# A change to a kernel

A Trainium2 kernel in raw Bass. Each change is traced through the code before it is run; then its result is given, and at the end why.

## The inputs

From the reference program:

~~~python
kernel_name = 'mk_vit_tower_d1_tok_img2048_r4_d8a93a'
~~~

The reference program's inputs, by name, type and shape:

~~~text
x: float32 [64, 64, 64, 2]
L0_tok_A: float32 [64, 64, 64, 2]
L0_tok_B: float32 [64, 64, 2]
L0_tok_log_dt: float32 [64, 1]
L0_attn_Wq: float32 [2048, 512]
L0_attn_Wk: float32 [2048, 512]
L0_attn_Wv: float32 [2048, 512]
L0_attn_Wo: float32 [512, 2048]
L0_ffn_Wg: float32 [512, 8]
L0_ffn_bg: float32 [8]
L0_ffn_Wgate: float32 [6, 512, 256]
L0_ffn_bgate: float32 [6, 256]
L0_ffn_Wup: float32 [6, 512, 256]
L0_ffn_bup: float32 [6, 256]
L0_ffn_Wdown: float32 [6, 256, 512]
L0_ffn_bdown: float32 [6, 512]
L0_ffn_Ws_up: float32 [512, 512]
L0_ffn_bs_up: float32 [512]
L0_ffn_Ws_down: float32 [512, 512]
L0_ffn_bs_down: float32 [512]
~~~

## The kernel

This version passes the check below. Parts that the changes do not touch are left out, as marked.

~~~python
from contextlib import ExitStack
import numpy as np
import concourse.bass as bass
from concourse import mybir
f32 = mybir.dt.float32
f32r = mybir.dt.float32r
ALU = mybir.AluOpType
ACT = mybir.ActivationFunctionType
AX = mybir.AxisListType.X
P = 128
HD, NS, SEQ, CH = 64, 64, 512, 64
QH, GH = 16, 4
NQ, NG = HD // QH, QH // GH
INV = 10
DBL = 8
XC = 2 ** DBL
D, NHEAD, DH = 512, 16, 128
KC = D // P
TOK = CH * HD
HALVES = 2
TH = TOK // HALVES
TG = 512
NTG, TPG = TH // TG, TG // P
NT = TH // P
T = HD
NEXP, TOPK, HID = 8, 6, 256
NSH = 2
HC = HID // P
ITEMS = NHEAD + TOPK + NSH
SCALE = float(DH) ** -0.5
MASKED = -1e30
EPS = 1e-5
WCOLS = 2 * KC * HID + HC * D
ACOLS = 3 * KC * DH + D
SCOLS = KC * HID + HC * D
class Steps:
    def __init__(self, names):
        self.at = {n: i + 1 for i, n in enumerate(names)}
        self.n = len(names)
    def after(self, q, *name):
        return q * self.n + self.at[name]
# ... lines 42 to 50 stand in the diff
        if k < INV - 1:
            act += [("N", k, g) for g in G]
    dve += [("P", g) for g in G]
    act += [("P", g) for g in G]
    pe += [("T", 0, g) for g in G] + [("b", g) for g in G]
    dve += [("T", 0, g) for g in G]
    dve += [(x, g) for g in G for x in ("b+", "b")]
    for j in range(DBL):
        pe += [("K", j, g) for g in G]
        dve += [("K", j, g) for g in G]
        act += [(x, j, g) for g in G for x in ("K", "X")]
        if j < DBL - 1:
# ... lines 63 to 69 stand in the diff
    PE, DV, AC = ssm_steps()
# ... lines 71 to 76 stand in the diff
        return m["bank"][g][:, :]
    def bank_b(g):
        return m["bank"][NG + g][:, :]
    def a4(g, cols):
        return bank_a(g)[:, 0:GH * cols].rearrange("p (h c) -> p h c", h=GH)
    def b4(g, cols):
        return bank_b(g)[:, 0:GH * cols].rearrange("p (h c) -> p h c", h=GH)
    def heads(q):
        return bass.ds(q * QH, QH)
# ... lines 86 to 95 stand in the diff
        with e.Fori(1, NQ) as q:
            for k in range(3):
# ... lines 98 to 109 stand in the diff
            for k in range(2 * NG):
                e.wait_ge(s["rows_out"][k], 16 * (q + 1))
                e.sem_inc(s["turn_sp"], 1)
            e.sem_inc(s["outb_free"], 1)
    def vector(e):
        v = nc.vector
# ... lines 116 to 137 stand in the diff
                            ALU.subtract).then_inc(s["link"], 1)
            for g in range(NG):
                e.wait_ge(s["pe"], PE.after(q, "G", g))
                v.tensor_copy(SR[:, grp(g), 0:64], a4(g, 128)[:, :, 0:64]).then_inc(s["dve"], 1)
            for g in range(NG):
                e.wait_ge(s["act"], AC.after(q, "G", g))
                v.tensor_reduce(m["rowsum"][:, grp(g)], SR[:, grp(g), 0:128], axis=AX, op=ALU.add,
                                apply_absolute_value=True).then_inc(s["dve"], 1)
            e.wait_ge(s["norm_ready"], q + 1)
            v.reciprocal(m["alpha"][:, :], m["norm"][:, :]).then_inc(s["link"], 1)
            e.wait_ge(s["link"], links * q + 4)
            for g in range(NG):
                by_alpha = m["alpha"][:, grp(g)].unsqueeze(2)
                v.tensor_tensor(SR[:, grp(g), 0:128], SR[:, grp(g), 0:128], by_alpha.to_broadcast([P, GH, 128]),
                                ALU.mult).then_inc(s["link"], 1)
                e.wait_ge(s["link"], links * q + 5 + g)
                v.tensor_tensor(SR[:, grp(g), 0:128], m["ident"][:, :].unsqueeze(1).to_broadcast([P, GH, 128]),
                                SR[:, grp(g), 0:128], ALU.subtract).then_inc(s["dve"], 1)
                v.tensor_tensor(SR[:, grp(g), 128:192], m["tmp"][:, grp(g), :], by_alpha.to_broadcast([P, GH, 64]),
                                ALU.mult).then_inc(s["dve"], 1)
            for k in range(INV):
                for g in range(NG):
                    e.wait_ge(s["pe"], PE.after(q, "N", k, g))
                    if k == INV - 1:
                        v.tensor_tensor(SR[:, grp(g), 128:192], SR[:, grp(g), 128:192],
                                        a4(g, 128)[:, :, 64:128], ALU.add).then_inc(s["dve"], 1)
                    else:
                        v.tensor_copy(SR[:, grp(g), 0:64], a4(g, 128)[:, :, 0:64]).then_inc(s["dve"], 1)
                        v.tensor_tensor(SR[:, grp(g), 128:192], SR[:, grp(g), 128:192],
                                        a4(g, 128)[:, :, 64:128], ALU.add).then_inc(s["dve"], 1)
            for g in range(NG):
                e.wait_ge(s["dve"], DV.after(q, "N", INV - 1, g))
                v.scalar_tensor_tensor(SR[:, grp(g), 0:64], SR[:, grp(g), 128:192], 2.0,
                                       eye.to_broadcast([P, GH, 64]), ALU.mult, ALU.subtract).then_inc(s["dve"], 1)
            def transposed(j, g):
                e.wait_ge(s["pe"], PE.after(q, "T", j, g))
                v.tensor_copy(ET[:, grp(g), :], b4(g, 128)).then_inc(s["dve"], 1)
            for g in range(NG):
                transposed(0, g)
            for g in range(NG):
                e.wait_ge(s["pe"], PE.after(q, "b", g))
                v.tensor_tensor(SR[:, grp(g), 128:129], m["b_all"][:, bass.ds(q * QH + g * GH, GH)].unsqueeze(2),
                                a4(g, 128)[:, :, 0:1], ALU.add).then_inc(s["dve"], 1)
                e.wait_ge(s["dve"], DV.after(q, "b+", g))
                v.tensor_tensor(SR[:, grp(g), 128:129], SR[:, grp(g), 128:129], half_dt(q, 1, GH, g * GH),
                                ALU.mult).then_inc(s["dve"], 1)
            for j in range(DBL):
                for g in range(NG):
                    e.wait_ge(s["pe"], PE.after(q, "K", j, g))
                    v.tensor_copy(SR[:, grp(g), 0:64], a4(g, 128)[:, :, 0:64]).then_inc(s["dve"], 1)
                if j < DBL - 1:
                    for g in range(NG):
                        transposed(j + 1, g)
# ... lines 191 to 214 stand in the diff
            beside_inverse(q)
            for k in range(INV - 1):
                for g in range(NG):
                    e.wait_ge(s["dve"], DV.after(q, "S", k, g))
                    rotate(SR[:, grp(g), :]).then_inc(s["act"], 1)
            for g in range(NG):
                e.wait_ge(s["dve"], DV.after(q, "P", g))
                rotate(SR[:, grp(g), :]).then_inc(s["act"], 1)
            for j in range(DBL):
                n = 2 ** j
                for g in range(NG):
                    e.wait_ge(s["dve"], DV.after(q, "K", j, g))
                    rotate(SR[:, grp(g), :]).then_inc(s["act"], 1)
                    if n < 64:
                        c.activation(SR[:, grp(g), 128 + n:128 + 2 * n], a4(g, 128)[:, :, 64:64 + n],
                                     ACT.Copy).then_inc(s["act"], 1)
                    elif n == 64:
                        c.activation(m["xk"][:, grp(g), 0:n], SR[:, grp(g), 128:192], ACT.Copy)
                        c.activation(m["xk"][:, grp(g), n:2 * n], a4(g, 128)[:, :, 64:128], ACT.Copy).then_inc(s["act"], 1)
                    else:
                        c.activation(m["xk"][:, grp(g), n:2 * n], b4(g, n), ACT.Copy).then_inc(s["act"], 1)
# ... lines 236 to 241 stand in the diff
                c.activation(m["outb"][:, g * GH + 2:g * GH + 4, :],
                             bank_b(g).rearrange("p (h c) -> p h c", h=2), ACT.Copy).then_inc(s["act"], 1)
    def gpsimd(e, beside_inverse):
        with e.Fori(0, NQ) as q:
            e.wait_ge(s["dve"], DV.after(q, "rowsum", NG - 1))
            e.sem_inc(s["turn_pool"], 1)
            nc.gpsimd.partition_all_reduce(m["norm"][:, :], m["rowsum"][:, :], P,
                                           bass.bass_isa.ReduceOp.max).then_inc(s["norm_ready"], 1)
            beside_inverse(q)
    def tensor(e):
        mm = nc.tensor.matmul
        def s_and_third(h):
# ... lines 254 to 260 stand in the diff
                last.then_inc(s["pe"], 1)
            for k in range(INV):
                for g in range(NG):
                    if k == 0:
                        e.wait_ge(s["dve"], DV.after(q, "Q", g))
                    else:
                        e.wait_ge(s["dve"], DV.after(q, "N", k - 1, g))
                        e.wait_ge(s["act"], AC.after(q, "N", k - 1, g))
                    for i in range(GH):
                        h = g * GH + i
                        last = mm(a4(g, 128)[:, i, :], SR[:, h, 0:128], s_and_third(h), start=True, stop=True)
                    last.then_inc(s["pe"], 1)
            def transpose(j, g):
                if j == 0:
                    e.wait_ge(s["act"], AC.after(q, "P", g))
                else:
                    e.wait_ge(s["dve"], DV.after(q, "K", j - 1, g))
                    e.wait_ge(s["act"], AC.after(q, "X", j - 1, g))
                for i in range(GH):
                    last = nc.tensor.transpose(b4(g, 128)[:, i, :], SR[:, g * GH + i, 0:128], m["ident"][:, :])
                last.then_inc(s["pe"], 1)
            for g in range(NG):
                transpose(0, g)
            e.wait_ge(s["small_in"][1], 16)
            for g in range(NG):
                e.wait_ge(s["dve"], DV.after(q, "T", 0, g))
                for i in range(GH):
                    h = g * GH + i
                    last = mm(a4(g, 128)[:, i, :], ET[:, h, :], m["b_all"][:, bass.ds(q * QH + h, P)],
                              start=True, stop=True)
                last.then_inc(s["pe"], 1)
            for j in range(DBL):
                n = 2 ** j
                for g in range(NG):
                    e.wait_ge(s["dve"], DV.after(q, "b", g) if j == 0 else DV.after(q, "T", j, g))
                    for i in range(GH):
                        h = g * GH + i
                        if n <= 64:
                            last = mm(a4(g, 128)[:, i, :], ET[:, h, :], s_and_third(h), start=True, stop=True)
                        else:
                            mm(a4(g, 128)[:, i, :], ET[:, h, :], SR[:, h, 0:128], start=True, stop=True)
                            last = mm(b4(g, n)[:, i, :], ET[:, h, :], m["xk"][:, h, 0:n], start=True, stop=True)
                    last.then_inc(s["pe"], 1)
                if j < DBL - 1:
                    for g in range(NG):
                        transpose(j + 1, g)
            e.wait_ge(s["dve"], DV.after(q, "C"))
            for g in range(NG):
                e.wait_ge(s["act"], AC.after(q, "X", DBL - 1, g))
                for i in range(GH):
                    h = g * GH + i
                    last = mm(a4(g, 128)[:, i, :], SR[:, h, 0:128], m["cy"][:, h, :], start=True, stop=True)
                last.then_inc(s["pe"], 1)
            for g in range(NG):
                e.wait_ge(s["act"], AC.after(q, "Y", g))
                for i in range(GH):
                    h = g * GH + i
                    bank = bank_a(g) if i < 2 else bank_b(g)
# ... lines 319 to 322 left out
def token_program(nc, ins, hbuf, wscr, out, m, s):
# ... lines 324 to 337 left out
    def w_hid(k, which, j):
        at = (which * KC + k) * HID + j * P
        return slice(at, at + P)
    def w_down(j, shared):
        at = (1 if shared else 2) * KC * HID + j * D
        return slice(at, at + D)
# ... lines 344 to 347 left out
    def split_hi(dst, src):
        return nc.scalar.activation(dst, src, ACT.Copy)
    def split_lo(dst, src, hi):
        return nc.vector.tensor_tensor(dst, src, hi.bitcast(f32), ALU.subtract)
# ... lines 352 to 354 left out
    def item_hi(e, n, par, cols, k):
# ... lines 356 to 358 left out
        nc.scalar.activation(m["whi"][:, par, a:b], m["raw"][:, a:b], ACT.Copy).then_inc(s["w_hi"], 1)
    def item_lo(e, n, par, cols, bias, between=()):
        for k, (a, b) in enumerate(pieces(cols)):
            e.wait_ge(s["w_hi"], 3 * n + k + 1)
            last = nc.gpsimd.tensor_tensor(m["wlo"][:, par, a:b], m["raw"][:, a:b],
                                           m["whi"][:, par, a:b].bitcast(f32), ALU.subtract)
# ... lines 365 to 375 left out
    def dve_stats(e, hf, phase, tg):
# ... lines 377 to 379 left out
        else:
            e.wait_ge(s["o_added"], 4 * (hf * (HU + VU) + HU - NTG + tg + 1) + 4)
# ... lines 382 to 385 left out
        e.sem_inc(s["turn_dve"], 1)
# ... lines 387 to 389 left out
    def dve_normalise(e, hf, phase, tg, i):
        g = norm_group(hf, phase, tg)
        if i == 0:
            e.wait_ge(s["ln_rstd"], g + 1)
            e.sem_inc(s["turn_dve"], 1)
        e.wait_ge(s["xn_turned"], g * TPG + i + 1)
        e.sem_inc(s["turn_dve"], 1)
        nc.vector.tensor_scalar(m["xn"][:, i % 2, :], m["acc"][:, tg * TPG + i, :], m["mean_var"][:, i, 0:1],
                                m["rstd"][:, i:i + 1], ALU.subtract, ALU.mult).then_inc(s["xn_ready"], 1)
    def dve_norm(e, hf, phase, tg, i):
# ... lines 400 to 402 left out
        split_lo(m["xlo"][:, :, cols], pairs(norm_bank(phase, tg, i)), m["xhi"][:, :, cols]).then_inc(s["x_split"], 1)
# ... lines 404 to 416 left out
    def pool_norm(e, hf, phase, tg):
        p, g = nc.gpsimd, norm_group(hf, phase, tg)
        e.wait_ge(s["ln_aggr"], g + 1)
        e.sem_inc(s["turn_pool"], 1)
# ... lines 421 to 426 left out
    def pe_norm(e, hf, phase, tg, i):
        tile = norm_group(hf, phase, tg) * TPG + i
        e.wait_ge(s["xn_ready"], tile + 1)
        e.wait_ge(s["x_split"], tile + 1)
# ... lines 431 to 433 left out
    def pe_gate(e, hf, tg):
        e.wait_ge(s["x_split"], (norm_group(hf, 1, tg) + 1) * TPG + 2)
# ... lines 436 to 439 left out
    def act_gate(e, hf, tg):
        e.wait_ge(s["gate_done"], hf * NTG + tg + 1)
        nc.scalar.activation(m["gate_t"][0:NEXP, :], BO0[0:NEXP, :], ACT.Copy).then_inc(s["gate_copied"], 1)
    def pe_turn_gate(e, hf, tg):
        e.wait_ge(s["gate_copied"], hf * NTG + tg + 1)
        e.sem_inc(s["turn_pe"], 1)
# ... lines 446 to 449 left out
    def norms_beside(step):
        inside = {("start", 0): (0, 1), ("first", 0): (0, 2), ("first", 1): (0, 3)}
        inside.update({("last", 5 + tg): (1, tg) for tg in range(3)})
        after = {("start", 0): (0, 2), ("first", 0): (0, 3)}
        after.update({("last", 4 + tg): (1, tg) for tg in range(NTG)})
        return inside.get(step), after.get(step)
    def pe_project(e, which, bank, free, done, u, n, hf, tg, par):
        if which == 1:
            e.wait_ge(s["w_ready"], n + 1)
            e.wait_ge(s["x_split"], hf * 2 * NT + (tg + 1) * TPG + 2)
# ... lines 460 to 464 left out
        last.then_inc(done, 1)
    def pe_scores(e, u):
        e.wait_ge(s["q_ready"], u + 2)
        e.wait_ge(s["k_ready"], u + 2)
        e.wait_ge(s["s_read"], u + 1)
# ... lines 470 to 478 left out
    def pe_turn_p(e, u, w):
        e.wait_ge(s["p_ready"], u + 1)
        e.wait_ge(s["o_added"], 4 * w + 3)
# ... lines 482 to 484 left out
    def pe_mix(e, u, w):
        e.wait_ge(s["pt_ready"], u + 1)
        e.wait_ge(s["v_ready"], u + 2)
        e.wait_ge(s["o_added"], 4 * w + 4)
# ... lines 489 to 492 left out
    def pe_out(e, u, w, par):
        e.wait_ge(s["y_split"], u + 1)
        for i in range(TPG):
            e.wait_ge(s["o_added"], 4 * w + i + 1)
# ... lines 497 to 506 left out
    def pe_attention(e, hf):
        def step(where, pair, k):
            first, last = where == "start", where == "last" and k == 2 * NTG - 1
            beside, _ = norms_beside((where, k))
            at = pair * 2 * NTG + k
            u, w = hf * HU + at, hf * (HU + VU) + at
# ... lines 513 to 538 left out
            if beside:
                pe_norm(e, hf, *beside, 2)
                pe_norm(e, hf, *beside, 3)
                e.wait_ge(s["x_split"], norm_group(hf, *beside) * TPG + 4)
# ... lines 543 to 548 left out
        with e.Fori(1, NHEAD // 2 - 1) as pair:
# ... lines 550 to 553 left out
    def act_attention(e, hf):
        def step(where, pair, k):
# ... lines 556 to 560 left out
            if not first:
                e.wait_ge(s["p_turned"], u + 1)
                nc.scalar.activation(m["pt"][:, :], BT, ACT.Copy).then_inc(s["pt_ready"], 1)
# ... lines 564 to 568 left out
            if not last:
                e.wait_ge(s["q_done"], nxt + 1)
                nc.scalar.activation(m["qt"][:, :], BQ, ACT.Copy).then_inc(s["q_ready"], 1)
# ... lines 572 to 577 left out
            if not last:
                e.wait_ge(s["row_sub"], nxt + 1)
                nc.scalar.activation(m["sm"][:, :, :], m["sm"][:, :, :], ACT.Exp).then_inc(s["p_exp"], 1)
                e.wait_ge(s["v_done"], nxt + 1)
                nc.scalar.activation(m["vt"][:, :], BV, ACT.Copy).then_inc(s["vt_copied"], 1)
# ... lines 583 to 587 left out
        with e.Fori(1, NHEAD // 2 - 1) as pair:
# ... lines 589 to 592 left out
    def add_output(e, w, tg, i):
        t = tg * TPG + i
        e.wait_ge(s["o_done"], 4 * w + i + 2)
        nc.vector.tensor_tensor(m["acc"][:, t, :], m["acc"][:, t, :], BO[i], ALU.add).then_inc(s["o_added"], 1)
    def dve_attention(e, hf):
        v = nc.vector
        rows = (slice(0, T), slice(T, P))
        def step(where, pair, k):
            first, last = where == "start", where == "last" and k == 2 * NTG - 1
            beside, after = norms_beside((where, k))
            at = pair * 2 * NTG + k
            u, w = hf * HU + at, hf * (HU + VU) + at
# ... lines 605 to 617 left out
            if not last:
                e.wait_ge(s["s_done"], nxt + 1)
                for r in rows:
                    got = v.scalar_tensor_tensor(m["sm"][r, :, :], pairs(BS)[r, :, r], SCALE,
                                                 m["mask"][r, :].unsqueeze(1).to_broadcast([T, TPG, T]),
                                                 ALU.mult, ALU.add)
                got.then_inc(s["s_read"], 1)
                e.wait_ge(s["s_read"], nxt + 2)
                v.tensor_reduce(m["rmax"][:, :], m["sm"][:, :, :], axis=AX, op=ALU.max).then_inc(s["row_max"], 1)
                e.wait_ge(s["row_max"], nxt + 1)
                v.tensor_tensor(m["sm"][:, :, :], m["sm"][:, :, :], m["rmax"][:, :].unsqueeze(2).to_broadcast([P, TPG, T]),
                                ALU.subtract).then_inc(s["row_sub"], 1)
# ... lines 630 to 634 left out
            if not last:
# ... lines 636 to 642 left out
                for r in rows:
                    got = v.tensor_tensor(m["prob"][r, :, r], m["sm"][r, :, :],
                                          m["rinv"][r, :].unsqueeze(2).to_broadcast([T, TPG, T]), ALU.mult)
# ... lines 646 to 655 left out
            if after:
                dve_stats(e, hf, *after)
# ... lines 658 to 661 left out
        with e.Fori(1, NHEAD // 2 - 1) as pair:
# ... lines 663 to 667 left out
    def dve_route(e, hf, part):
# ... lines 669 to 671 left out
        def link(op):
# ... lines 673 to 679 left out
        link(v.tensor_tensor(m["before"][:, :, :, :], by_j, by_e, ALU.is_gt))
        link(v.tensor_tensor(m["ties"][:, :, :, :], by_j, by_e, ALU.is_equal))
        link(v.tensor_tensor(m["ties"][:, :, :, :], m["ties"][:, :, :, :],
                             m["tri"][:, :, :].unsqueeze(1).to_broadcast([P, RT, NEXP, NEXP]), ALU.mult))
        link(v.tensor_tensor(m["before"][:, :, :, :], m["before"][:, :, :, :], m["ties"][:, :, :, :], ALU.add))
        link(v.tensor_reduce(m["keep"][:, tiles, :], m["before"][:, :, :, :], axis=AX, op=ALU.add))
        link(v.tensor_scalar(m["keep"][:, tiles, :], m["keep"][:, tiles, :], TOPK - 0.5, None, ALU.is_lt))
        link(v.tensor_reduce(m["gmax"][:, tiles], gate, axis=AX, op=ALU.max))
        link(v.tensor_tensor(gate, gate, m["gmax"][:, tiles].unsqueeze(2).to_broadcast([P, RT, NEXP]), ALU.subtract))
        e.wait_ge(s["gate_exp"], hf * 2 + part + 1)
        link(v.tensor_tensor(gate, gate, m["keep"][:, tiles, :], ALU.mult))
        link(v.tensor_reduce(m["gmax"][:, tiles], gate, axis=AX, op=ALU.add))
        link(v.reciprocal(m["gmax"][:, tiles], m["gmax"][:, tiles]))
        link(v.tensor_tensor(m["w8"][:, tiles, 0:TOPK], gate[:, :, 0:TOPK],
                             m["gmax"][:, tiles].unsqueeze(2).to_broadcast([P, RT, TOPK]), ALU.mult))
        link(v.tensor_copy(m["w8hi"][:, tiles, :], m["w8"][:, tiles, :]))
        e.wait_ge(s["w_turned"], hf * NTG + 2 * part + 1)
        link(v.tensor_copy(m["ws"][:, :, 0:NEXP], m["w8hi"][:, tiles, :].bitcast(f32)))
        link(v.tensor_tensor(m["ws"][:, :, 32:32 + NEXP], m["w8"][:, tiles, :], m["w8hi"][:, tiles, :].bitcast(f32), ALU.subtract))
        link(v.tensor_copy(m["ws"][:, :, 64:64 + NEXP], m["w8hi"][:, tiles, :].bitcast(f32)))
        link(v.tensor_copy(m["ws"][:, :, 96:96 + NEXP], m["w8"][:, tiles, :]))
        assert made[0] == ROUTE_END
    ROUTE_SUB, ROUTE_END = 8, 17
    def act_gate_exp(e, hf, part):
        tiles = slice(part * RT, (part + 1) * RT)
        e.wait_ge(s["route"], (hf * 2 + part) * ROUTE_END + ROUTE_SUB)
        nc.scalar.activation(m["gate"][:, tiles, :], m["gate"][:, tiles, :], ACT.Exp).then_inc(s["gate_exp"], 1)
    def act_weights(e, hf, tg):
# ... lines 708 to 710 left out
        nc.scalar.activation(m["w3t"][:, group_cols(tg)], BR[tg % 2], ACT.Copy)
        nc.scalar.activation(m["w8t"][96:128, tg % 2, :], BR[tg % 2][96:128, :], ACT.Copy).then_inc(s["wt_ready"], 1)
    def pe_turn_weights(e, hf, part):
        e.wait_ge(s["route"], (hf * 2 + part + 1) * ROUTE_END)
        for tg in (2 * part, 2 * part + 1):
            if part:
                e.wait_ge(s["wt_ready"], hf * NTG + tg - 1)
            else:
                e.sem_inc(s["turn_pe"], 1)
# ... lines 720 to 722 left out
    def pe_hidden(e, v, r, n, hf, tg, par, shared, chunks=range(HC)):
        e.wait_ge(s["w_ready"], n + 1)
        e.wait_ge(s["x_split"], hf * 2 * NT + NT + (tg + 1) * TPG + 2)
        for j in chunks:
            for which, bank, done in ((0, BG[j], s["g_done"]), (1, BU[j], s["u_done"])):
                if which and shared:
                    continue
                if which:
                    e.wait_ge(s["u_used"], 2 * r + j + 1)
# ... lines 732 to 737 left out
                last.then_inc(done, 1)
    def pe_down(e, v, w, k8, par, shared, bias=False):
        slot = k8 % 2
        e.wait_ge(s["hid_split"], 2 * v + 4)
        for i in range(TPG):
            e.wait_ge(s["o_added"], 4 * w + i + 1)
# ... lines 744 to 751 left out
    def pe_experts(e, hf):
        v0, w0, r0, n0 = hf * VU, hf * (HU + VU) + HU, hf * TOPK * NTG, hf * ITEMS + NHEAD
        def step(at, item, k, shared, next_shared, norm=False, last=False):
            if not last:
                pe_hidden(e, v0 + at + 1, r0 + at + 1, n0 + item + (1 if k % NTG == NTG - 1 else 0), hf,
# ... lines 757 to 760 left out
            pe_down(e, v0 + at, w0 + at, k, k // NTG, shared, bias=shared and k >= NTG)
# ... lines 762 to 764 left out
        with e.Fori(0, 2) as pair:
# ... lines 766 to 771 left out
    def act_experts(e, hf):
        v0, r0, n0 = hf * VU, hf * TOPK * NTG, hf * ITEMS + NHEAD
        def hidden(at, k, shared):
            silu(at, k)
            split(at, k, shared)
        def silu(at, k):
            par, v = k // NTG, v0 + at
            for j in range(HC):
                e.wait_ge(s["g_done"], 2 * v + j + 1)
                e.wait_ge(s["hid_split"], 2 * v + j + 1)
                nc.scalar.activation(m["sg"][:, j, :], BG[j], ACT.Silu,
                                     bias=m["ebias"][:, par, j:j + 1]).then_inc(s["g_used"], 1)
        def split(at, k, shared):
            slot, v, r = k % 2, v0 + at, r0 + at
# ... lines 786 to 791 left out
        def step(at, item, k, next_shared, cols, norm=False, last=False):
            if not last:
                hidden(at + 1, (k + 1) % 8, next_shared)
# ... lines 795 to 803 left out
        with e.Fori(0, 2) as pair:
# ... lines 805 to 810 left out
    def dve_experts(e, hf):
        vec = nc.vector
        v0, w0, r0 = hf * VU, hf * (HU + VU) + HU, hf * TOPK * NTG
        def hidden(at, half_at, k, shared):
            par, slot = k // NTG, k % 2
            v, r = v0 + at, r0 + at
            for j in range(HC if not shared else 0):
                e.wait_ge(s["g_used"], 2 * v + j + 3)
                e.wait_ge(s["u_done"], 2 * r + j + 1)
                vec.scalar_tensor_tensor(m["sg"][:, j, :], BU[j], m["ebias"][:, par, HC + j:HC + j + 1],
                                         m["sg"][:, j, :], ALU.add, ALU.mult).then_inc(s["u_used"], 1)
                e.wait_ge(s["u_used"], 2 * r + j + 3)
                e.wait_ge(s["wb_loaded"][slot], 16 * (hf * (TOPK * NTG // 2) + half_at + 1))
                vec.tensor_tensor(m["sg"][:, j, :], m["sg"][:, j, :], m["wb"][:, slot, :], ALU.mult).then_inc(s["hd_ready"], 1)
            for j in range(HC):
                e.wait_ge(s["hid_hi"], 2 * v + j + 1)
                split_lo(m["hlo"][:, slot, j, :], m["sg"][:, j, :], m["hhi"][:, slot, j, :]).then_inc(s["hid_split"], 1)
        def step(at, half_next, k, next_shared, stats=False, norm=False, last=False):
            if not last:
                hidden(at + 1, half_next, (k + 1) % 8, next_shared)
# ... lines 831 to 836 left out
            for i in range(TPG):
                add_output(e, w0 + at, k % NTG, i)
# ... lines 839 to 844 left out
        with e.Fori(0, 2) as pair:
# ... lines 846 to 851 left out
    def load_item(e, n, src, cols):
        e.wait_ge(s["w_ready"], n)
        e.dma_start(m["raw"][:, 0:cols], src).then_inc(s["raw_loaded"], 16)
# ... lines 855 to 860 left out
    def sync(e):
        for half in range(HALVES):
# ... lines 863 to 866 left out
            with e.Fori(1, NHEAD) as head:
                load_item(e, n0 + head, ins["wattn"][bass.ds(head, 1), :, :].squeeze(0), ACOLS)
            load_item(e, n0 + NHEAD, ins["wexp"][0], WCOLS + 2 * HC)
# ... lines 870 to 874 left out
            def weights_back(ex, tg):
                r = (half * TOPK + ex) * NTG + tg
                e.wait_ge(s["hd_ready"], 2 * r + 2)
                e.dma_start(m["wb"][:, tg % 2, :],
                            wscr[half, bass.ds(ex, 1), group_cols(tg)].squeeze(0).partition_broadcast(P))\
                 .then_inc(s["wb_loaded"][tg % 2], 16)
            with e.Fori(0, TOPK - 1) as ex:
                load_item(e, n0 + NHEAD + 1 + ex, ins["wexp"][bass.ds(ex + 1, 1), :, :].squeeze(0), WCOLS + 2 * HC)
                for tg in range(NTG):
                    weights_back(ex, tg)
            load_item(e, n0 + NHEAD + TOPK, ins["wsh"][0], SCOLS + HC)
            for tg in range(NTG):
                weights_back(TOPK - 1, tg)
            load_item(e, n0 + NHEAD + TOPK + 1, ins["wsh"][1], SCOLS + HC)
            load_item(e, n0 + ITEMS, ins["wattn"][0], ACOLS)
            def store_group(tg):
                w = half * (HU + VU) + HU + VU - NTG + tg
                e.wait_ge(s["o_added"], 4 * (w + 1) + 4)
# ... lines 893 to 905 left out
    def vector(e):
        dve_stats(e, 0, 0, 0)
        dve_norm_alone(e, 0, 0, 0)
        with e.Fori(0, HALVES) as hf:
# ... lines 910 to 916 left out
    def scalar(e):
        for i in range(TPG):
            act_norm(e, 0, 0, 0, i)
        with e.Fori(0, HALVES) as hf:
# ... lines 921 to 930 left out
    def tensor(e):
        for i in range(TPG):
            pe_norm(e, 0, 0, 0, i)
        with e.Fori(0, HALVES) as hf:
            pe_attention(e, hf)
            first = hf * VU, hf * TOPK * NTG, hf * ITEMS + NHEAD, hf, 0, 0, False
            e.wait_ge(s["o_added"], 4 * (hf * (HU + VU) + HU) + 2)
# ... lines 938 to 949 left out
            e.sem_inc(s["turn_pe"], 1)
            pe_experts(e, hf)
    def gpsimd(e):
        pool_norm(e, 0, 0, 0)
        with e.Fori(0, HALVES) as hf:
# ... lines 955 to 959 left out
            with e.Fori(1, NHEAD // 2 - 1) as pair:
                for k in range(2):
                    item_lo(e, n0 + pair * 2 + k + 1, (k + 1) % 2, ACOLS, 0)
            item_lo(e, n0 + NHEAD - 1, 1, ACOLS, 0)
            item_lo(e, n0 + NHEAD, 0, WCOLS, 2 * HC,
                    between=[lambda tg=tg: pool_norm(e, hf, 1, tg) for tg in range(2)])
            pool_norm(e, hf, 1, 2)
            pool_norm(e, hf, 1, 3)
            with e.Fori(0, 2) as pair:
                for k in range(2):
                    item_lo(e, n0 + NHEAD + pair * 2 + k + 1, (k + 1) % 2, WCOLS, 2 * HC)
            item_lo(e, n0 + NHEAD + TOPK - 1, 1, WCOLS, 2 * HC)
            for k in range(2):
                item_lo(e, n0 + NHEAD + TOPK + k, k, SCOLS, HC)
            item_lo(e, n0 + ITEMS, 0, ACOLS, 0,
                    between=[lambda: None, lambda: pool_norm(e, hf + 1, 0, 0)])
    def first_item_hi(e, q):
        e.wait_ge(s["raw_loaded"], 16)
        part = bass.ds(q * (ACOLS // NQ), ACOLS // NQ)
        nc.scalar.activation(m["whi"][:, 0, part], m["raw"][:, part], ACT.Copy).then_inc(s["first_hi"], 1)
    def first_item_lo(e, q):
        part = bass.ds(q * (ACOLS // NQ), ACOLS // NQ)
        e.wait_ge(s["first_hi"], q + 1)
        nc.gpsimd.tensor_tensor(m["wlo"][:, 0, part], m["raw"][:, part], m["whi"][:, 0, part].bitcast(f32),
                                ALU.subtract).then_inc(s["first_lo"], 1)
    return dict(sync=sync, vector=vector, scalar=scalar, tensor=tensor, gpsimd=gpsimd,
                first_item_hi=first_item_hi, first_item_lo=first_item_lo)
def program(nc, ins, out):
    hbuf = nc.dram_tensor("hidden_rows", [CH, HD, SEQ], f32, kind="Internal").ap()
    wscr = nc.dram_tensor("routed_weights", [HALVES, NEXP, TH], f32, kind="Internal").ap()
    buffers, sems = {}, {}
    with ExitStack() as ctx:
        buffers.update({n: ctx.enter_context(nc.sbuf_tensor(n, shape, dt)) for n, shape, dt in (
            ("whi", [P, 2, WCOLS], f32r), ("wlo", [P, 2, WCOLS], f32r), ("raw", [P, WCOLS + 2 * HC], f32),
            ("ebias", [P, 2, 2 * HC], f32), ("xn", [P, 2, D], f32),
            ("ident", [P, P], f32), ("mask", [P, T], f32), ("tri", [P, NEXP, NEXP], f32),
            ("neg_half", [P, TPG], f32), ("sign", [P, 1], f32),
            ("stats", [P, TPG, 6], f32), ("mean_var", [P, TPG, 2], f32), ("var_eps", [P, TPG], f32),
            ("rstd", [P, TPG], f32), ("wg_raw", [P, KC, NEXP], f32), ("wg_hi", [P, KC, NEXP], f32r),
# ... lines 999 to 1005 stand in the diff
        ctx.enter_context(nc.sbuf_tensor("arena", [P, size // 4], f32))
        def lay(offset, tensors):
            for n, shape, dt in tensors:
                buffers[n] = nc.alloc_sbuf_tensor_at(n, [P] + shape, dt, offset=at + offset)
# ... lines 1010 to 1016 stand in the diff
        after_att = lay(work, [(n, [TG], f32) for n in ("qt", "kt", "vt", "v", "pt", "gate_t")]
            + [("yhi", [TG], f32r), ("ylo", [TG], f32r), ("prob", [TPG, P], f32), ("sm", [TPG, T], f32),
               ("rmax", [TPG], f32), ("rsum", [TPG], f32), ("rinv", [TPG], f32)])
        after_hid = lay(work, (("sg", [HC, TG], f32), ("hhi", [2, HC, TG], f32r), ("hlo", [2, HC, TG], f32r)))
        lay(work + 20 * 1024, (("before", [NT // 2, NEXP, NEXP], f32), ("ties", [NT // 2, NEXP, NEXP], f32),
                               ("w3t", [TH], f32r), ("ws", [NT // 2, P], f32), ("wb", [2, TG], f32)))
        lay(work + 38 * 1024, (("bd_tmp", [D], f32r),))
        assert max(after_att, after_hid) <= work + 20 * 1024
# ... lines 1025 to 1031 stand in the diff
            "x_hi", "x_split", "gate_done", "gate_copied", "gate_turned", "gate_exp", "route", "w_turned", "wt_ready", "gate_read",
            "q_done", "k_done", "v_done", "s_done", "y_done", "y_hi",
            "q_ready", "k_ready", "v_ready", "pt_ready", "y_split", "s_read", "row_max", "row_sub", "p_exp",
            "row_sum", "row_inv", "p_ready", "p_turned", "vt_copied", "v_turned", "o_done", "o_added",
            "g_done", "u_done", "g_used", "u_used", "hd_ready", "hid_hi", "hid_split")})
        for n, k in (("small_in", 2), ("ssm_in", 3), ("rows_out", 2 * NG), ("acc_loaded", NTG), ("out_stored", NTG),
                     ("w_out", NTG), ("wb_loaded", 2), ("bd_part", 3)):
            sems[n] = [ctx.enter_context(nc.semaphore(f"{n}{i}")) for i in range(k)]
        m, s = buffers, sems
        ssm = ssm_program(nc, ins, hbuf, m, s)
        tok = token_program(nc, ins, hbuf, wscr, out, m, s)
        block = ctx.enter_context(nc.Block())
        @block.sync
        def _(e):
            ssm["sync"](e, lambda: e.dma_start(m["raw"][:, 0:ACOLS], ins["wattn"][0]).then_inc(s["raw_loaded"], 16))
            e.dma_start(m["wg_raw"][:, :, :], ins["wg"]).then_inc(s["wg_loaded"], 16)
            e.dma_start(m["bg"][:, :], ins["bg"].partition_broadcast(P)).then_inc(s["bg_loaded"], 16)
            e.wait_ge(s["zeroed"], 4)
            for k in range(3):
                e.dma_start(m["xn"][32 * k:32 * k + TOPK + 1, 0, :], ins["bdown"]).then_inc(s["bd_part"][k], 16)
            e.sem_inc(s["outb_free"], 1)
            ssm["store"](e)
            tok["sync"](e)
        @block.gpsimd
        def _(e):
            p = nc.gpsimd
            p.memset(m["ident"][:, :], 0.0).then_inc(s["zeroed"], 1)
            p.memset(m["mask"][:, :], 0.0).then_inc(s["zeroed"], 1)
            p.memset(m["tri"][:, :, :], 1.0).then_inc(s["zeroed"], 1)
            p.memset(m["xn"][:, 0, :], 0.0).then_inc(s["zeroed"], 1)
            p.memset(m["w8"][:, :, :], 0.0).then_inc(s["zeroed"], 1)
            e.wait_ge(s["zeroed"], 5)
            p.affine_select(out=m["ident"][:, :], in_=m["ident"][:, :], compare_op=ALU.not_equal, fill=1.0,
                            base=0, pattern=[[-1, P]], channel_multiplier=1).then_inc(s["ident_ready"], 1)
            e.wait_ge(s["ident_ready"], 1)
            for k, r in enumerate((slice(0, T), slice(T, P))):
                p.affine_select(out=m["mask"][r, :], in_=m["mask"][r, :], compare_op=ALU.is_ge, fill=MASKED,
                                base=0, pattern=[[-1, T]], channel_multiplier=1).then_inc(s["zeroed"], 1)
                e.wait_ge(s["zeroed"], 6 + k)
            p.affine_select(out=m["tri"][:, :, :], in_=m["tri"][:, :, :], compare_op=ALU.is_gt, fill=0.0,
                            base=0, pattern=[[1, NEXP], [-1, NEXP]], channel_multiplier=0)
            p.memset(m["neg_half"][:, :], -0.5)
            p.memset(m["w8"][:, :, TOPK:TOPK + 1], 1.0).then_inc(s["consts_ready"], 1)
            e.wait_ge(s["consts_ready"], 1)
            ssm["gpsimd"](e, lambda q: tok["first_item_lo"](e, q))
            e.wait_ge(s["first_lo"], NQ)
            e.sem_inc(s["w_ready"], 1)
            tok["gpsimd"](e)
# ... lines 1080 to 1086 stand in the diff
            ssm["vector"](e)
            e.wait_ge(s["bd_hi"], 2)
            nc.vector.tensor_tensor(m["wg_lo"][:, :, :], m["wg_raw"][:, :, :], m["wg_hi"][:, :, :].bitcast(f32), ALU.subtract)
            nc.vector.tensor_tensor(m["bd3"][64:128, :], m["xn"][64:128, 0, :], m["bd_tmp"][64:128, :].bitcast(f32),
                                    ALU.subtract).then_inc(s["router_ready"], 1)
            nc.vector.memset(m["ws"][:, :, :], 0.0)
            e.wait_ge(s["bg_loaded"], 16)
            tok["vector"](e)
        @block.scalar
        def _(e):
            e.sem_inc(s["g_used"], 2)
            e.sem_inc(s["q_ready"], 1)
            e.sem_inc(s["w_hi"], 3)
            ssm["scalar"](e, lambda q: tok["first_item_hi"](e, q))
            e.wait_ge(s["wg_loaded"], 16)
            nc.scalar.activation(m["wg_hi"][:, :, :], m["wg_raw"][:, :, :], ACT.Copy).then_inc(s["bd_hi"], 1)
            for k in range(3):
                e.wait_ge(s["bd_part"][k], 16)
            nc.scalar.activation(m["bd3"][0:64, :], m["xn"][0:64, 0, :], ACT.Copy)
            nc.scalar.activation(m["bd_tmp"][64:128, :], m["xn"][64:128, 0, :], ACT.Copy).then_inc(s["bd_hi"], 1)
            tok["scalar"](e)
        @block.tensor
        def _(e):
            e.sem_inc(s["o_done"], 1)
            e.sem_inc(s["xn_turned"], 2)
            e.sem_inc(s["w_turned"], 1)
            e.wait_ge(s["ident_ready"], 1)
            ssm["tensor"](e)
            e.wait_ge(s["router_ready"], 1)
            tok["tensor"](e)
    return nc
def kernel(x, L0_tok_A, L0_tok_B, L0_tok_log_dt, L0_attn_Wq, L0_attn_Wk, L0_attn_Wv, L0_attn_Wo, L0_ffn_Wg,
           L0_ffn_bg, L0_ffn_Wgate, L0_ffn_bgate, L0_ffn_Wup, L0_ffn_bup, L0_ffn_Wdown, L0_ffn_bdown,
           L0_ffn_Ws_up, L0_ffn_bs_up, L0_ffn_Ws_down, L0_ffn_bs_down):
    import concourse.bacc as bacc
    from concourse.bass_utils import run_bass_kernel_spmd
# ... lines 1123 to 1133 left out
    arrays = {
        "a": a.transpose(3, 1, 0, 2).reshape(P, HD, NS),
        "at": a.transpose(3, 2, 0, 1).reshape(P, HD, NS),
        "b": b.transpose(2, 1, 0).reshape(P, HD),
        "c": np.asarray(x).transpose(3, 2, 1, 0).reshape(P, HD, CH),
        "log_dt": np.asarray(L0_tok_log_dt).reshape(HD),
# ... lines 1140 to 1149 left out
    ins = {n: nc.dram_tensor(f"in_{n}", v.shape, mybir.dt.from_np(v.dtype), kind="ExternalInput").ap()
           for n, v in arrays.items()}
    out = nc.dram_tensor("out", [CH, HD, D], f32, kind="ExternalOutput").ap()
    program(nc, ins, out)
    result = run_bass_kernel_spmd(nc, [{f"in_{n}": v for n, v in arrays.items()}], core_ids=[0])
    return result.results[0]["out"]
~~~

## The check

Each version is built for the chip and then run in the instruction-level simulator with its race detector on. The run must end, and the outputs must be finite and agree with the reference within bounds. A version can fail by a data race, a semaphore race, a deadlock, NaN or inf, wrong values, a read of memory that it has not written, or a refusal by the build. The simulator fills memory that was never written with NaN and refuses most reads of bytes that still belong to an earlier tile.

## Change 1, to the kernel above

~~~diff
--- before.py
+++ after.py
@@ -42,9 +42,9 @@
 def ssm_steps():
     G = range(NG)
     pe = [("G", g) for g in G]
-    dve = [("B", g) for g in G] + [("G", g) for g in G] + [("rowsum", g) for g in G]
+    dve = [("G", g) for g in G] + [("rowsum", g) for g in G]
     dve += [(x, g) for g in G for x in ("M", "Q")]
-    act = [("B", g) for g in G] + [("G", g) for g in G]
+    act = [("G", g) for g in G]
     for k in range(INV):
         pe += [("N", k, g) for g in G]
         dve += [(x, k, g) for g in G for x in ("S", "N") if x == "N" or k < INV - 1]
@@ -63,7 +63,7 @@
             pe += [("T", j + 1, g) for g in G]
             dve += [("T", j + 1, g) for g in G]
     pe += [("Y", g) for g in G] + [("F", g) for g in G]
-    dve += [("C",)] + [("F", g) for g in G]
+    dve += [("C",)]
     act += [("Y", g) for g in G] + [("F", g) for g in G]
     return Steps(pe), Steps(dve), Steps(act)
 def ssm_program(nc, ins, hbuf, m, s):
@@ -71,6 +71,7 @@
     SR = m["zmat"]
     ET = m["zmat_t"]
     lo, hi = slice(0, 64), slice(64, 128)
+    AT = HD
     def grp(g):
         return slice(g * GH, (g + 1) * GH)
     def bank_a(g):
@@ -86,10 +87,11 @@
     def half_dt(q, cols, count=QH, at=0):
         return m["hdt"][:, bass.ds(q * QH + at, count)].unsqueeze(2).to_broadcast([P, count, cols])
     def sync(e, after_first):
-        e.dma_start(m["hdt"][:, :], ins["log_dt"].partition_broadcast(P)).then_inc(s["small_in"][0], 16)
+        e.dma_start(m["hdt"][:, 0:HD], ins["log_dt"].partition_broadcast(P)).then_inc(s["small_in"][0], 16)
         e.dma_start(m["b_all"][:, 0:HD], ins["b"]).then_inc(s["small_in"][1], 16)
         def load(q):
-            for k, (dst, src) in enumerate(((m["a_all"], "a"), (m["at_all"], "at"), (m["c_all"], "c"))):
+            for k, (dst, src) in enumerate(((m["aat"][:, 0:AT, :], "a"), (m["aat"][:, AT:, :], "at"),
+                                            (m["c_all"][:, :, :], "c"))):
                 e.dma_start(dst[:, heads(q), :], ins[src][:, heads(q), :]).then_inc(s["ssm_in"][k], 16)
         load(0)
         after_first()
@@ -98,12 +100,15 @@
                 e.wait_ge(s["ssm_in"][k], 16 * q)
             e.sem_inc(s["turn_sp"], 1)
             load(q)
+        e.wait_ge(s["ssm_in"][0], 16 * NQ)
+        e.sem_inc(s["ssm_in"][0], 16)
     def store(e):
         with e.Fori(0, NQ) as q:
             for g in range(NG):
-                for done, steps in ((s["dve"], DV), (s["act"], AC)):
-                    e.wait_ge(done, steps.after(q, "F", g))
-                    e.sem_inc(s["turn_sp"], 1)
+                e.wait_ge(s["out_copied"], NG * (q + 1) + g + 1)
+                e.sem_inc(s["turn_sp"], 1)
+                e.wait_ge(s["act"], AC.after(q, "F", g))
+                e.sem_inc(s["turn_sp"], 1)
                 for blk in range(2):
                     e.dma_start(hbuf[:, bass.ds(q * QH + g * GH, GH), blk * XC:(blk + 1) * XC],
                                 m["outb"][64 * blk:64 * blk + 64, grp(g), :]).then_inc(s["rows_out"][2 * g + blk], 16)
@@ -116,22 +121,26 @@
         v.memset(m["sign"][0:64, :], 1.0).then_inc(s["const_v"], 1)
         v.memset(m["sign"][64:128, :], -1.0).then_inc(s["const_v"], 1)
         v.memset(m["b_all"][:, HD:], 0.0)
+        v.memset(m["hdt"][:, HD:], 0.0)
         v.memset(m["cy"][:, :, 64:128], 0.0)
         e.wait_ge(s["const_v"], 2)
         e.wait_ge(s["ident_ready"], 1)
         eye = m["ident"][:, 0:64].unsqueeze(1)
         links = 4 + NG
-        with e.Fori(0, NQ) as q:
+        def form_b(q, freed):
             e.wait_ge(s["ssm_in"][0], 16 * (q + 1))
             e.wait_ge(s["dt_ready"], 1)
-            v.tensor_tensor(m["tmp"][:, :, :], m["a_all"][:, heads(q), :], half_dt(q, 64), ALU.mult).then_inc(s["link"], 1)
+            v.tensor_tensor(m["tmp"][:, :, :], m["aat"][:, heads(q), :], half_dt(q, 64), ALU.mult).then_inc(s["link"], 1)
             e.wait_ge(s["link"], links * q + 1)
             for g in range(NG):
+                freed(g)
                 v.tensor_tensor(SR[:, grp(g), 0:64], eye.to_broadcast([P, GH, 64]), m["tmp"][:, grp(g), :],
-                                ALU.subtract).then_inc(s["dve"], 1)
+                                ALU.subtract).then_inc(s["b_formed"], 1)
+        form_b(0, lambda g: None)
+        with e.Fori(0, NQ) as q:
             e.wait_ge(s["ssm_in"][1], 16 * (q + 1))
-            e.wait_ge(s["dve"], DV.after(q, "B", NG - 1))
-            v.scalar_tensor_tensor(m["tmp"][:, :, :], m["at_all"][:, heads(q), :], m["sign"][:, 0:1],
+            e.wait_ge(s["b_formed"], NG * (q + 1))
+            v.scalar_tensor_tensor(m["tmp"][:, :, :], m["aat"][:, bass.ds(q * QH + AT, QH), :], m["sign"][:, 0:1],
                                    half_dt(q, 64), ALU.mult, ALU.mult).then_inc(s["link"], 1)
             e.wait_ge(s["link"], links * q + 2)
             v.tensor_tensor(m["tmp"][:, :, :], eye.to_broadcast([P, QH, 64]), m["tmp"][:, :, :],
@@ -191,24 +200,27 @@
             e.wait_ge(s["ssm_in"][2], 16 * (q + 1))
             v.tensor_scalar(m["cy"][:, :, 0:64], m["c_all"][:, heads(q), :], m["sign"][:, 0:1], None,
                             ALU.mult).then_inc(s["dve"], 1)
+            form_b(q + 1, lambda g: e.wait_ge(s["pe"], PE.after(q, "Y", g)))
             e.wait_ge(s["outb_free"], q + 1)
             for g in range(NG):
                 e.wait_ge(s["pe"], PE.after(q, "F", g))
                 v.tensor_copy(m["outb"][:, g * GH:g * GH + 2, :],
-                              bank_a(g).rearrange("p (h c) -> p h c", h=2)).then_inc(s["dve"], 1)
+                              bank_a(g).rearrange("p (h c) -> p h c", h=2)).then_inc(s["out_copied"], 1)
     def scalar(e, beside_inverse):
         c = nc.scalar
         e.wait_ge(s["small_in"][0], 16)
-        c.activation(m["hdt"][:, :], m["hdt"][:, :], ACT.Exp).then_inc(s["link_a"], 1)
+        c.activation(m["hdt"][:, 0:HD], m["hdt"][:, 0:HD], ACT.Exp).then_inc(s["link_a"], 1)
         e.wait_ge(s["link_a"], 1)
-        c.activation(m["hdt"][:, :], m["hdt"][:, :], ACT.Copy, scale=0.5).then_inc(s["dt_ready"], 1)
+        c.activation(m["hdt"][:, 0:HD], m["hdt"][:, 0:HD], ACT.Copy, scale=0.5).then_inc(s["dt_ready"], 1)
         def rotate(z):
             c.activation(z[lo, :, 64:128], z[hi, :, 0:64], ACT.Copy, scale=-1.0)
             return c.activation(z[hi, :, 64:128], z[lo, :, 0:64], ACT.Copy)
+        def turn_b(q):
+            for g in range(NG):
+                e.wait_ge(s["b_formed"], NG * q + g + 1)
+                rotate(SR[:, grp(g), :]).then_inc(s["b_turned"], 1)
+        turn_b(0)
         with e.Fori(0, NQ) as q:
-            for g in range(NG):
-                e.wait_ge(s["dve"], DV.after(q, "B", g))
-                rotate(SR[:, grp(g), :]).then_inc(s["act"], 1)
             for g in range(NG):
                 e.wait_ge(s["dve"], DV.after(q, "G", g))
                 rotate(SR[:, grp(g), :]).then_inc(s["act"], 1)
@@ -236,6 +248,7 @@
             for g in range(NG):
                 e.wait_ge(s["pe"], PE.after(q, "Y", g))
                 c.activation(m["cy"][:, grp(g), 64:128], a4(g, 128)[:, :, 0:64], ACT.Copy).then_inc(s["act"], 1)
+            turn_b(q + 1)
             e.wait_ge(s["outb_free"], q + 1)
             for g in range(NG):
                 e.wait_ge(s["pe"], PE.after(q, "F", g))
@@ -254,7 +267,8 @@
             return SR[:, h, :].rearrange("p (b c) -> p b c", b=3)[:, 0:3:2, :]
         with e.Fori(0, NQ) as q:
             for g in range(NG):
-                e.wait_ge(s["act"], AC.after(q, "B", g))
+                e.wait_ge(s["b_turned"], NG * q + g + 1)
+                e.wait_ge(s["out_copied"], NG * q + g + 1)
                 for i in range(GH):
                     h = g * GH + i
                     last = mm(a4(g, 128)[:, i, :], SR[:, h, 0:128], SR[:, h, 0:128], start=True, stop=True)
@@ -999,7 +1013,7 @@
             ("wg_lo", [P, KC, NEXP], f32r), ("bg", [P, NEXP], f32), ("bd3", [P, D], f32r),
             ("gate", [P, NT, NEXP], f32), ("keep", [P, NT, NEXP], f32), ("gmax", [P, NT], f32),
             ("w8", [P, NT, NEXP], f32), ("w8hi", [P, NT, NEXP], f32r),
-            ("b_all", [P, HD + P - 1], f32), ("hdt", [P, HD], f32), ("rowsum", [P, QH], f32),
+            ("b_all", [P, HD + P - 1], f32), ("hdt", [P, HD + QH], f32), ("rowsum", [P, QH], f32),
             ("alpha", [P, QH], f32), ("norm", [P, QH], f32))})
         at = nc.sbuf_base
         size = 4 * (3 * NT * D + 10 * 1024)
@@ -1010,7 +1024,7 @@
                 offset += -(-4 * int(np.prod(shape)) // 32) * 32
             assert offset <= size
             return offset
-        lay(0, (("a_all", [HD, NS], f32), ("at_all", [HD, NS], f32), ("c_all", [HD, CH], f32),
+        lay(0, (("aat", [2 * HD, NS], f32), ("c_all", [HD, CH], f32),
                 ("zmat", [QH, 3 * NS], f32), ("zmat_t", [QH, P], f32), ("xk", [QH, XC], f32),
                 ("cy", [QH, P], f32), ("outb", [QH, XC], f32), ("tmp", [QH, NS], f32)))
         work = lay(0, (("acc", [NT, D], f32), ("xhi", [KC, TH], f32r), ("xlo", [KC, TH], f32r)))
@@ -1025,7 +1039,7 @@
         buffers["w8t"] = buffers["xn"]
         buffers["bank"] = [ctx.enter_context(nc.psum_tensor(f"bank{i}", [P, 512], f32)) for i in range(8)]
         sems.update({n: ctx.enter_context(nc.semaphore(n)) for n in (
-            "const_v", "link", "link_a", "dt_ready", "dve", "act", "pe", "norm_ready", "outb_free",
+            "const_v", "link", "link_a", "dt_ready", "b_formed", "b_turned", "out_copied", "dve", "act", "pe", "norm_ready", "outb_free",
             "turn_sp", "turn_pool", "turn_dve", "turn_pe", "zeroed", "ident_ready", "consts_ready", "w8_ones", "bd_loaded", "wg_loaded",
             "bg_loaded", "bd_hi", "router_ready",
             "raw_loaded", "first_hi", "first_lo", "w_hi", "w_ready", "ln_stats", "ln_aggr", "ln_eps", "ln_rstd", "xn_ready", "xn_turned",
@@ -1080,7 +1094,7 @@
         @block.vector
         def _(e):
             for sem, credit in ((s["k_ready"], 1), (s["v_ready"], 1),
-                                (s["s_read"], 1), (s["x_split"], 2), (s["o_added"], 4), (s["u_used"], 2), (s["hid_split"], 2),
+                                (s["s_read"], 1), (s["out_copied"], NG), (s["x_split"], 2), (s["o_added"], 4), (s["u_used"], 2), (s["hid_split"], 2),
                                 (s["hd_ready"], 4)):
                 e.sem_inc(sem, credit)
             e.wait_ge(s["consts_ready"], 1)
~~~

### Trace

1. The hunks in order.
 - `ssm_steps`: drops "B" from `dve` and `act`, and "F" from `dve`.
 - `AT = HD` is new.
 - `sync`: `hdt` load narrowed to `0:HD`; `a` and `at` load into the halves of one `aat`; an extra wait and `sem_inc` on `ssm_in[0]`.
 - `store`: waits on `out_copied` in place of DV "F".
 - `vector`: memset of `hdt[:, HD:]`; `form_b(q, freed)` called once before the loop and as `form_b(q + 1, ...)` after "C"; new sem `b_formed`; the "F" copy increments `out_copied`.
 - `scalar`: `hdt` narrowed; `turn_b` before the loop and after "Y"; new sem `b_turned`.
 - `tensor`: "G" waits on `b_turned` and `out_copied`.
 - Allocation: `hdt` is HD+QH, `aat` is [128, 64]; three semaphores; a credit of NG on `out_copied`.

2. Do the step tables still match the increments? Form-B subtracts now do `.then_inc(s["b_formed"], 1)`, B rotates increment `b_turned`, and outb copies on DVE increment `out_copied`. ACT's F copy still increments `act`, and ("F", g) remains there. The printed waits on DV "B", AC "B" and DV "F" are all replaced. Lines 319 to 322 are left out; they close PE's F loop. Tables and increments agree.

3. `link` values: `links = 8`. `form_b(0)` makes 1. Trip 0: STT 2, subtract 3, reciprocal 4, four alpha products 5 to 8. Then `form_b(1)` makes 9 and waits `links*1 + 1 = 9`. Trip 1 waits 10 at its STT, and its "+4" wait is 12. `form_b(4)` makes and waits 33. Every count fits.

4. Does the last trip, q=3, run past data or block? `form_b(4, ...)` waits `ssm_in[0]` at 80. SP does four loads to 64, waits for `16 * NQ` = 64, then `sem_inc(..., 16)` gives 80. Loads do not wait for compute, so SP reaches that line. Each load waits for the earlier count of the same semaphore, so two DMAs never fill it together, and the extra 16 follows a wait for 64. Vector's 64 can be met only by DMAs, and its 80 only by that increment. No ambiguous wait.

5. What does `form_b(4)` read? `heads(4)` is rows 64:80 of `aat`, which is `at` group 0, landed under `ssm_in[1]`, already waited for by vector in trip 0. `half_dt(4, 64)` is `hdt[:, 64:80]`, exactly the new columns, written by `v.memset(m["hdt"][:, HD:], 0.0)` on the same engine with many waited increments between. The product is finite and zero. The STT's `bass.ds(q * QH + AT, QH)` ends at 48+64+16 = 128, the bound. ACT's Exp now covers only `0:HD`, so the memset columns are disjoint from the DMA and both activations. Closed.

6. Can `form_b(q + 1)` overwrite live bytes? It writes `tmp`: the last readers are the "Q" products on DVE, and later DVE waits such as DV "N" cover them. It writes `SR[:, grp(g), 0:64]` after `freed(g)`, a wait for PE "Y" g. PE Y is the last printed reader of `SR[:, h, 0:128]`; it itself waits `AC.after(q, "X", 7, g)`, which follows ACT's last rotate reading those columns. PE's K matmuls precede Y in program order, and the Trainium skill says matmuls complete in order. F's operands are on left-out lines; the printed lines build `cy` through Y and `xk` through X for it. `turn_b(q + 1)` writes columns 64:128 after `b_formed`, hence after Y. Ordered.

7. The STT of the next trip overwrites `tmp`. `e.wait_ge(s["b_formed"], NG * (q + 1))`: 4 at q=0, 8 at q=1, 16 at q=3; `form_b(0)` supplies 4 and each trailing call 4 more. All four subtracts that read `tmp` are therefore complete. The subtract's own read of the product is covered by the `link` wait.

8. PSUM. Trip q+1's G writes all 512 columns of `bank_a(g)`, which DVE's F copy of trip q reads. PE waits `out_copied` at `NG*q + g + 1`. With credit 4, trip 0 passes on the credit alone (1 to 4); trip 1, g=0 needs 5, the first copy of trip 0; trip 3, g=3 needs 16, the last copy of trip 2. Exact. `bank_b(g)`, read by ACT's F copy, is next written by T 0, which waits for AC "P" of the next trip, later on ACT's `act` count. ACT's Y read of `bank_a` precedes F because PE waits for AC "Y". No bank conflict is left open.

9. Store counts: `NG*(q+1) + g + 1` is 5 at q=0, g=0 (credit 4 plus one copy) and 20 at q=3, g=3; total increments are 4+16 = 20. The credit precedes the copies in vector's program, as one increment of 4.

10. Is there a cycle? Order in trip q: DVE does C, then waits PE Y. PE Y waits C and AC X, both earlier. ACT copies Y, then `turn_b(q+1)` waits `b_formed`, which needs PE Y and SP's early loads. PE F waits AC Y, already issued before `turn_b`. DVE then waits `outb_free`, which SP raises from the previous group's store. PE's next G waits rotates and copies, neither of which needs G. `turn_b(0)` needs only `form_b(0)`. No cycle.

11. Do the surplus writes of `form_b(4)` and `turn_b(4)` collide with the token buffers laid over the arena? Offsets: `aat` 0 to 32 KiB, `c_all` to 48, `zmat` 48 to 60, `tmp` 108 to 112; `acc` covers 0 to 32, `xhi` 32 to 64, `yhi`/`ylo` 108 to 112. `acc` overlays the `aat` rows that `form_b(4)` reads. SP's store waits `out_copied` up to 20, from DVE copies issued after the waited `link` 33, and waits AC "F" of q=3, which follows `turn_b(4)` on ACT's strict FIFO queue. The `acc` load lines are left out, but `tok["sync"]` runs after `ssm["store"]`. `xhi` is written by ACT after a chain starting at that load. `yhi` comes later still. Closed.

12. Space. Fixed tensors, rounded to 32 bytes: weights 61456 (`whi`, `wlo`, `raw`) with `raw` padded 61472; `ebias` 32, `xn` 4096, `ident` 512, `mask` and `tri` 512, small norm tensors 256, router weights 384, `bg` 32, `bd3` 2048, gate group 2112, `b_all` 768, `hdt` 320, last three 192. That is 72736; the arena is 139264; total 212000 against about 208 KiB. The growth is 64 bytes and about 800 remain. `aat` replaces two equal tensors, so `lay` offsets are unchanged.

13. Values for G: trips 1 to 3 use I − A·dt/2 of their own group from `form_b(q+1)` with `heads(q+1)` and `half_dt(q+1)`, the formula of the removed block. Dynamic slices of an access pattern already occur in `ins[src][:, heads(q), :]`. The new vector ops start every SBUF input at partition 0, one quadrant.

14. Weighing: no fault was found. The riskiest access is the early write of `SR[:, grp(g), 0:64]` and the surplus fourth call; `e.wait_ge(s["pe"], PE.after(q, "Y", g))` closes the first, and the `hdt` memset with SP's extra 16 closes the second. The forecast is a pass, with small doubt over the left-out F lines and the builder's handling of the engine increment on a DMA semaphore.

Verdict before the run: it passes the check (chance of passing: 88 in 100).

### Result

The version passed the check.

## Why change 1 passed

A near version failed with a data race:

~~~text
PsumBankConflict: PSUM bank conflict (core 0): PE WRITE(bank0) and the earlier DVE READ(bank0) both use PSUM bank 0, partitions 0-31, and nothing orders them: the earlier instruction is DVE instruction #192 and engine PE is only synchronized with DVE instructions through #188.
Prior Instruction I-1556 : DVE TensorCopy wait:S[pe]>=R[DVE_tmp_1553] out=[dt.float32@outb_55_set:[[4096, 128], [1, 512]]] in=[dt.float32@bank0_set:[[512, 128], [1, 512]]]  update:S[dve]++1
[cut]
~~~

From that version to this one (the hunks that bear on the fault; 3 others are left out):

~~~diff
--- before.py
+++ after.py
@@ -205,5 +206,5 @@
                 e.wait_ge(s["pe"], PE.after(q, "F", g))
                 v.tensor_copy(m["outb"][:, g * GH:g * GH + 2, :],
-                              bank_a(g).rearrange("p (h c) -> p h c", h=2)).then_inc(s["dve"], 1)
+                              bank_a(g).rearrange("p (h c) -> p h c", h=2)).then_inc(s["out_copied"], 1)
     def scalar(e, beside_inverse):
         c = nc.scalar
@@ -268,4 +269,5 @@
             for g in range(NG):
                 e.wait_ge(s["b_turned"], NG * q + g + 1)
+                e.wait_ge(s["out_copied"], NG * q + g + 1)
                 for i in range(GH):
                     h = g * GH + i
@@ -1093,5 +1095,5 @@
         def _(e):
             for sem, credit in ((s["k_ready"], 1), (s["v_ready"], 1),
-                                (s["s_read"], 1), (s["x_split"], 2), (s["o_added"], 4), (s["u_used"], 2), (s["hid_split"], 2),
+                                (s["s_read"], 1), (s["out_copied"], NG), (s["x_split"], 2), (s["o_added"], 4), (s["u_used"], 2), (s["hid_split"], 2),
                                 (s["hd_ready"], 4)):
                 e.sem_inc(sem, credit)
~~~

The easiest break is `bank_a(g)`. Change 1 issues `form_b(q + 1, ...)` before the F copies, so `b_formed` and `b_turned` can reach their counts while DVE has yet to read `bank_a(g)`, which the next trip's G matmuls overwrite. In the starting kernel the B subtracts came after the F copies, and the wait on `AC.after(q, "B", g)` rested on a `dve` count that included those copies.

Now `e.wait_ge(s["out_copied"], NG * q + g + 1)` gives that order. With the credit of 4, trip 0 needs 1 to 4, and trip 1, g=0 needs 5, the first copy of trip 0.

The near version lacks that wait, and its copy increments `dve`. The message names the pair: a PE write to bank0 and the earlier DVE `TensorCopy` #192 into `outb`, with PE synchronized only through #188. Four subtracts followed by the g=0 copy fit that gap, so #188 is likely the g=0 subtract.

The deciding rule comes from the message and the PSUM page: a PE write and a DVE read of one bank and quadrant must be ordered. The page gives `PSUM_COLLISION` and wrong data when they overlap on the chip; not run here.

The trace in hindsight. The forecast was right. Step 8 decided it: it takes the next trip's G write against the F copy's read and closes it with `out_copied`, needing 5 at trip 1, g=0 and 16 at trip 3, g=3; both recount correctly. Step 14 ranks the `SR` write and the surplus call `form_b(4)` as riskier, though the near version broke at the bank. Step 6 rested on left-out lines for F's operands, and step 11 for the `acc` load. The simulator pass settles, for the simulator, the doubt in step 14 about the builder and the `sem_inc` on `ssm_in[0]`.

To carry over. When a next-trip producer is hoisted above a read of PSUM, check whether the consumer's wait also ordered that read; if it did, look for a new wait counting the read itself, and recount its credit per trip.
